# A change to a kernel

A Trainium2 kernel in raw Bass. Each change is traced through the code before it is run; then its result is given, and at the end why.

## The inputs

From the reference program:

~~~python
kernel_name = 'mk_conv_seq_d2_conv_nchw256_8379a1'
_drawn_inputs = setup_inputs
def setup_inputs(seed: int = 0):
    np.random.seed(seed)
    _w = jnp.asarray
    def _rec_inputs():
        import jax
        import jax.numpy as jnp
        _gk = jax.random.key(seed)
        x = -0.0002928 + 1 * jax.random.normal(jax.random.fold_in(_gk, 1), (4, 256, 64, 64), jnp.float32)
        return x
    x = _rec_inputs()
    def _L0_conv_setup():
        import jax, jax.numpy as jnp
        import numpy as np
        from jax import lax
        B, C, H, W = (4, 256, 64, 64)
        DN = ('NCHW', 'OIHW', 'NCHW')
        key = jax.random.key(seed)
        k1, k2, k3, k4, k5 = jax.random.split(key, 5)
        x = jax.random.normal(k1, (B, C, H, W), dtype=jnp.float32)
        w1 = jax.random.normal(k2, (128, C, 7, 7), dtype=jnp.float32) * 0.02
        b1 = jax.random.normal(k3, (128,), dtype=jnp.float32) * 0.02
        w2 = jax.random.normal(k4, (49, 128, 1, 1), dtype=jnp.float32) * 0.02
        b2 = jax.random.normal(k5, (49,), dtype=jnp.float32) * 0.02
        return {'x': x, 'w1': w1, 'b1': b1, 'w2': w2, 'b2': b2}
    _L0_conv_all = _L0_conv_setup()
    _L0_conv_in = {k: v for k, v in _L0_conv_all.items() if k in ('w1', 'b1', 'w2', 'b2', )}
    del _L0_conv_all
    def _L1_conv_setup():
        import jax, jax.numpy as jnp
        import numpy as np
        LN_EPS = 1e-05
        key = jax.random.key(seed)
        k0, k1, k2, k3, k4 = jax.random.split(key, 5)
        B_, F_, H_, T_ = (8, 256, 64, 512)
        S = 32
        x = jax.random.normal(k0, (B_, F_, H_, T_), dtype=jnp.float32)
        A = 0.1 * jax.random.normal(k1, (S, S), dtype=jnp.float32)
        Bvec = 0.1 * jax.random.normal(k2, (S,), dtype=jnp.float32)
        Cmat = 0.1 * jax.random.normal(k3, (S, F_), dtype=jnp.float32)
        D = 0.1 * jax.random.normal(k4, (F_,), dtype=jnp.float32)
        ln_w = jnp.ones((F_,), dtype=jnp.float32)
        ln_b = jnp.zeros((F_,), dtype=jnp.float32)
        return {'x': x, 'A': A, 'Bvec': Bvec, 'Cmat': Cmat, 'D': D, 'ln_w': ln_w, 'ln_b': ln_b}
    _L1_conv_all = _L1_conv_setup()
    _L1_conv_in = {k: v for k, v in _L1_conv_all.items() if k in ('A', 'Bvec', 'Cmat', 'D', 'ln_w', 'ln_b', )}
    del _L1_conv_all
    return {
        "x": x,
        "L0_conv_w1": _L0_conv_in["w1"],
        "L0_conv_b1": _L0_conv_in["b1"],
        "L0_conv_w2": _L0_conv_in["w2"],
        "L0_conv_b2": _L0_conv_in["b2"],
        "L1_conv_A": _L1_conv_in["A"],
        "L1_conv_Bvec": _L1_conv_in["Bvec"],
        "L1_conv_Cmat": _L1_conv_in["Cmat"],
        "L1_conv_D": _L1_conv_in["D"],
        "L1_conv_ln_w": _L1_conv_in["ln_w"],
        "L1_conv_ln_b": _L1_conv_in["ln_b"],
    }
def setup_inputs(seed=0):
    import zlib
    import numpy as np
    out = dict(_drawn_inputs(seed))
    spreads = {'L1_conv_ln_w': (1.0, 0.2), 'L1_conv_ln_b': (0.0, 0.1)}
    factors = {'L0_conv_b1': 8.0, 'L0_conv_b2': 3.067}
    for name, (base, spread) in spreads.items():
        noise = np.random.default_rng([zlib.crc32(name.encode()), seed]).standard_normal(out[name].shape)
        drawn = base * np.exp(spread * noise) if base else spread * noise
        out[name] = jnp.asarray(drawn.astype(out[name].dtype))
    for name, factor in factors.items():
        out[name] = (out[name] * factor).astype(out[name].dtype)
    return out
~~~

## The kernel

This version passes the check below. Parts that the changes do not touch are left out, as marked.

~~~python
from contextlib import ExitStack
import concourse.bass as bass
from concourse import mybir
F32 = mybir.dt.float32
F16 = mybir.dt.float16
U32 = mybir.dt.uint32
ALU = mybir.AluOpType
ACT = mybir.ActivationFunctionType
AX = mybir.AxisListType.X
ABSMAX = bass.bass_isa.ReduceOp.absmax
P = 128
BATCH, CH, HEIGHT, WIDTH = 4, 256, 64, 64
HALVES = CH // P
MID = 128
K7 = 7
TAPS = K7 * K7
ROWS, COLS = HEIGHT // 2, WIDTH // 2
PAD = 3
PROWS, PCOLS = ROWS + 2 * PAD, COLS + 2 * PAD
TILE_ROWS = ROWS // 2
VROWS = TILE_ROWS + 2
UNITS = BATCH * 2
STREAMS = 4 * 2 * K7 + K7
DIRECT = 4 * 2 * K7
TILES = 2 * (ROWS // 4)
BROWS = 4 + 2 * PAD
BANK = 512
LO = 64
STATE = 32
LN_EPS = 1e-5
SEL_TAPS = ((0, 7), (3, 7), (2, 7), (1, 7), (0, 6), (0, 5), (0, 4))
SEL_AT = PAD * COLS + COLS - 1 - PAD
ATT_SCALE = 4096.0
# ... lines 34 to 39 stand in the diff
    with ExitStack() as ctx:
        def sb(name, shape, dt=F32):
            return ctx.enter_context(nc.sbuf_tensor(name, shape, dt))
        def sem(name):
            return ctx.enter_context(nc.semaphore(name))
        xv = x.rearrange("b (h p) (r e) w -> b e h p r w", p=P, e=2)
        ov = out.rearrange("b (h p) (r e) w -> b e h p r w", p=P, e=2)
        id32 = sb("id32", [P, P])
        id16 = sb("id16", [P, P], F16)
        sel = sb("sel", [P, len(SEL_TAPS), (BROWS + 4) * COLS], F16)
        ones = sb("ones", [P, P])
        eps = sb("eps", [P, 1])
        W = sb("W", [P, 2, HALVES, STREAMS, TAPS], F16)
        bias = sb("bias", [P, 1])
        winv = sb("winv", [P, 1])
        yc = sb("yc", [P, HALVES, WIDTH])
        dcol = sb("dcol", [P, HALVES])
        lnw = sb("lnw", [P, HALVES])
        lnb = sb("lnb", [P, HALVES])
        raw = sb("raw", [P, 2, HALVES, PROWS, WIDTH])
        X = sb("X", [P, 2, HALVES, 2, ROWS, PCOLS], F16)
        V = sb("V", [P, 2, 2, HALVES, 2, VROWS, PCOLS], F16)
        raw_in = [sem("raw_in_even"), sem("raw_in_odd")]
        T = sb("T", [P, 2, VROWS, WIDTH])
# ... lines 64 to 66 left out
        with ExitStack() as early:
            def tmp(name, shape, dt=F32):
                return early.enter_context(nc.sbuf_tensor(name, shape, dt))
            def ptmp(name, shape):
                return early.enter_context(nc.psum_tensor(name, shape, F32))
            w1raw = tmp("w1raw", [P, HALVES, P * TAPS])
            wc = tmp("wc", [P, HALVES, K7, K7 * TAPS])
            ut = tmp("ut", [P, HALVES, 2, 2, K7 * TAPS])
            w2raw = tmp("w2raw", [TAPS, MID])
            w2t = tmp("w2t", [MID, MID])
            b1col = tmp("b1col", [MID, 1])
            b2col = tmp("b2col", [P, 1])
            wmax = tmp("wmax", [P, HALVES * K7 + 1])
            wall = tmp("wall", [P, 1])
            wsc = tmp("wsc", [P, 6])
            powA = tmp("powA", [STATE, 2, 2, STATE])
            states = tmp("states", [STATE, WIDTH])
            cm = tmp("cm", [STATE, CH])
            pst = ptmp("pst", [P, 2, BANK])
            pcomp = ptmp("pcomp", [P, 3, 2 * BANK])
        HL = sb("HL", [P, 16, P], F16)
        AT = sb("AT", [P, 2, ROWS + 12, COLS], F16)
        Z = sb("Z", [P, TILE_ROWS, 2, COLS])
        E = sb("E", [P, 16, TAPS])
        st = sb("st", [P, 4, 16])
        XT = sb("XT", [P, 2, TILES, HALVES, P], F16)
        band = sb("band", [P, 2, TILES, BROWS, COLS], F16)
        tg = sb("tg", [P, HALVES, 16, WIDTH])
        o = sb("o", [P, 2, HALVES, 16, WIDTH])
        chs = sb("chs", [P, 2 * BANK])
        rs = sb("rs", [P, 2 * BANK])
        ms = ctx.enter_context(nc.psum_tensor("ms", [P, 2, BANK], F32))
        cv = ctx.enter_context(nc.psum_tensor("cv", [P, 2, BANK], F32))
# ... lines 100 to 106 stand in the diff
        s_comp, s_wcp, s_wmax, s_wall = sem("composite_ready"), sem("composite_copied"), sem("wmax_steps"), sem("wmax_all")
        s_wscale, s_u = sem("wscale_steps"), sem("row_transform_steps")
        w_high, w_low = sem("w_high"), sem("w_low")
        s_bsum, s_bias = sem("bias_summed"), sem("bias_steps")
        s_at, s_pow, s_powc = sem("a_turned"), sem("powers_ready"), sem("powers_copied")
        s_yc, s_ycc = sem("yc_ready"), sem("yc_copied")
        late_cleared = sem("late_cleared")
        cv_zeroed = sem("cv_zeroed")
        amax_part, amax_all, scale_steps = sem("amax_part"), sem("amax_all"), sem("scale_steps")
        xhi, xlo = sem("x_high"), sem("x_low")
        tsum, vhi, vlo = sem("transform_sum"), sem("v_high"), sem("v_low")
        conv_done, z_evac = sem("conv_phase_done"), sem("logits_added")
        lt_ready, soft, exp_done = sem("logits_turned"), sem("softmax_steps"), sem("exp_done")
        hl_hi, ht_ready, at_copy = sem("att_high"), sem("att_turned"), sem("att_copied")
        sel_done, bhi, blo = sem("band_spread"), sem("band_high"), sem("band_low")
        y_done, t_made, gelu_done, o_made = sem("y_done"), sem("t_made"), sem("gelu_done"), sem("o_made")
        os_made, mean_done, d_made = sem("os_made"), sem("mean_done"), sem("centred")
        sq_made, ss_made, var_done = sem("squared"), sem("ss_made"), sem("var_done")
        ln_done, rstd, normed, affine = sem("ln_done"), sem("rstd"), sem("normed"), sem("affine_done")
        out_dma = sem("out_dma")
        xt_done, xt_high, xt_low = sem("x_turned"), sem("x_turned_high"), sem("x_turned_low")
        def weight_parts():
            for part, u in ((0, 0), (4, 3), (3, 2), (1, None), (2, None)):
                for h in range(HALVES):
                    if part == 4:
                        yield (h, DIRECT, K7, wc[:, h, u, :], 3)
                    elif u is None:
                        yield (h, 14 * part, 14, ut[:, h, part - 1], 4)
                    else:
                        yield (h, 14 * part, 14, wc[:, h, u:u + 5:4, :], 3)
# ... lines 137 to 142 left out
        column = lambda a: a.rearrange("(p o) -> p o", o=1)
        block = ctx.enter_context(nc.Block())
        @block.sync
        def _(sp):
# ... lines 147 to 160 left out
            sp.dma_start(w2raw[:, :], w2.rearrange("k m a b -> k (m a b)")).then_inc(s_w2, 16)
            for h in range(HALVES):
                sp.dma_start(w1raw[:, h, :],
                             w1.rearrange("m (h c) a b -> h m (c a b)", h=HALVES)[h]).then_inc(s_w1[h], 16)
# ... lines 165 to 173 left out
        def _(pool):
# ... lines 175 to 177 left out
            def unit(n, par, tail=True, prep=True):
                if tail:
                    m = n - 1
                    for q in range(2):
# ... lines 182 to 184 left out
                        nc.gpsimd.tensor_tensor(chs[:, :], o[:, q, 0].rearrange("p r w -> p (r w)"),
                                                o[:, q, 1].rearrange("p r w -> p (r w)"), ALU.add).then_inc(os_made, 1)
                        pool.wait_ge(sq_made, 4 * m + 2 * q + 2)
                        pool.wait_ge(mean_done, 2 * m + q + 1)
                        nc.gpsimd.tensor_tensor(chs[:, :], tg[:, 0].rearrange("p r w -> p (r w)"),
                                                tg[:, 1].rearrange("p r w -> p (r w)"), ALU.add).then_inc(ss_made, 1)
                if prep:
# ... lines 192 to 194 left out
            def constants():
                for n, t in enumerate((id32, id16)):
# ... lines 197 to 202 left out
                for slot in range(2):
                    for r in (0, PAD + ROWS):
                        nc.gpsimd.memset(raw[:, slot, :, r:r + PAD, :], 0.0).then_inc(s_border, 1)
                for c in (0, PAD + COLS):
                    nc.gpsimd.memset(X[:].rearrange("p l h w r c -> p (l h w r) c")[:, :, c:c + PAD],
                                     0.0).then_inc(s_border, 1)
                    nc.gpsimd.memset(V[:].rearrange("p s l h w r c -> p (s l h w r) c")[:, :, c:c + PAD],
                                     0.0).then_inc(s_border, 1)
                nc.gpsimd.memset(sel[:, :, :], 0.0).then_inc(s_sel, 1)
                for n, base in enumerate((0, -LO)):
                    pool.wait_ge(s_sel, 7 * n + 1)
                    for s, (v0, v1) in enumerate(SEL_TAPS):
                        v = sel[:, s, SEL_AT:SEL_AT + K7 * COLS].rearrange("p (u c) -> p u c", u=K7)[:, :, v0:v1]
                        nc.gpsimd.affine_select(out=v, in_=v, compare_op=ALU.not_equal, fill=1.0, base=base - v0,
                                                pattern=[[-K7, K7], [-1, v1 - v0]],
                                                channel_multiplier=1).then_inc(s_sel, 1)
            constants()
            pool.wait_ge(s_wmax, HALVES * K7 + 1)
            nc.gpsimd.partition_all_reduce(wall[:, :], wmax[:, HALVES * K7:], P, ABSMAX).then_inc(s_wall, 1)
# ... lines 222 to 225 left out
            unit(7, 1, prep=False)
            unit(8, 0, prep=False)
        @block.tensor
        def _(pe):
            def conv(n, first, last, warm=True):
                n_zero = not warm
                for step in range(first, last):
# ... lines 233 to 242 left out
                    if j < 28:
                        h, s = j // 14, j % 14
                        g, v, slot = s // K7, s % K7, p % 2
                        stream = 14 * TRANSFORM[p] + s
                        mov = lambda l, w: V[:, slot, l, h, w, 2 * g:2 * g + TILE_ROWS, v:v + COLS]
                    else:
                        if j == 28:
                            pe.wait_ge(xlo, 2 * n + 2)
                        h, v = (j - 28) // K7, (j - 28) % K7
                        stream = DIRECT + v
                        mov = lambda l, w: X[:, l, h, w, p:ROWS:2, v:v + COLS]
                    for k, (wl, xl) in enumerate(((0, 0), (0, 1), (1, 0))):
                        for w in range(2):
                            ins = pe.matmul(cv[LO * w:LO * w + TAPS, p % 2, :], W[:, wl, h, stream, :], mov(xl, w),
                                            start=(j == 0 and k == 0),
                                            stop=(j == PHASE_STEPS[p] - 1 and k == 2))
                    if j == PHASE_STEPS[p] - 1:
                        ins.then_inc(conv_done, 1)
            def turn_logits(m):
                pe.wait_ge(z_evac, 6 * m + 6)
                for t in range(8):
                    ins = pe.transpose(ms[:, t // 4, (t % 4) * P:(t % 4 + 1) * P],
                                       Z[:, 2 * t:2 * t + 2].rearrange("p a e c -> p (a e c)"), id32[:, :])
# ... lines 266 to 319 left out
            def turn_x(n, par, g, warm=True):
# ... lines 321 to 324 left out
                for t in range(2):
                    for h in range(HALVES):
# ... lines 327 to 329 left out
                        ins = pe.transpose(wk[:, g % 4, c:c + P], rows[:, w:4 * WIDTH:2], id32[:, :])
                ins.then_inc(xt_done, 1)
            def unit(n, par):
# ... lines 333 to 339 left out
                    conv(n, (17, 20)[r > 0] + 2 * max(r - 1, 0), 20 + 2 * r)
                    spread(m, r)
                for y in range(8):
                    conv(n, (38, 42)[y > 0] + 2 * max(y - 1, 0), 42 + 2 * y)
                    apply(m, y)
                conv(n, 56, MEAN_0)
                mean(m, 0)
                conv(n, MEAN_0, VARIANCE_0)
                variance(m, 0)
                conv(n, VARIANCE_0, MEAN_1)
                mean(m, 1)
                conv(n, MEAN_1, VARIANCE_1)
                variance(m, 1)
                conv(n, VARIANCE_1, 84)
                for g in range(8):
                    conv(n, (84, 88)[g > 0] + 2 * max(g - 1, 0), 88 + 2 * g)
# ... lines 356 to 398 stand in the diff
            conv(0, 42, 84, warm=False)
            for g in range(8):
                turn_x(0, 0, g, warm=False)
            conv(0, 84, 140, warm=False)
            pe.wait_ge(s_sel, 15)
            pe.wait_ge(s_const, 2)
            with nc.tensor.Fori(0, UNITS // 2 - 1) as i:
                unit(2 * i + 1, 1)
                unit(2 * i + 2, 0)
            unit(UNITS - 1, 1)
            m = UNITS - 1
            turn_logits(m)
            turn_attention(m, 0)
            turn_attention(m, 1)
            for r in range(BROWS):
                spread(m, r)
# ... lines 415 to 420 left out
        def _(act):
            def v_high(n, par, p, cold=False):
                if not (cold and p < 2):
                    act.wait_ge(conv_done, 4 * n + p - 1)
                for h in range(HALVES):
                    act.wait_ge(tsum, 8 * n + 2 * p + h + 1)
                    nc.scalar.activation(V[:, p % 2, 0, h, :, :, PAD:PAD + COLS],
                                         T[:, h].rearrange("p r (c w) -> p w r c", w=2), ACT.Identity,
                                         scale=sc[:, par, 3:4]).then_inc(vhi, 1)
            def x_high(n, par):
                for h in range(HALVES):
                    nc.scalar.activation(X[:, 0, h, :, :, PAD:PAD + COLS],
                                         raw[:, par, h, PAD:PAD + ROWS, :].rearrange("p r (c w) -> p w r c", w=2),
                                         ACT.Identity, scale=sc[:, par, 3:4]).then_inc(xhi, 1)
# ... lines 435 to 439 left out
            def softmax(m):
# ... lines 441 to 443 left out
                nc.scalar.copy(HL[:, :, 0:TAPS], E[:, :, :]).then_inc(hl_hi, 1)
# ... lines 445 to 459 left out
            def squares(m, q):
                act.wait_ge(o_made, 8 * m + 8)
                if q:
                    act.wait_ge(ss_made, 2 * m + 1)
                for h in range(HALVES):
                    act.wait_ge(d_made, 4 * m + 2 * q + h + 1)
                    nc.scalar.activation(tg[:, h], o[:, q, h], ACT.Square).then_inc(sq_made, 1)
            def finish(m, q):
                if q == 0:
                    act.preload_act_table_set("natural_log_exp_and_others")
                act.wait_ge(var_done, 2 * m + q + 1)
                nc.scalar.activation(rs[:, :], ms[:].rearrange("p a b -> p (a b)"), ACT.Ln,
                                     bias=eps[:, :]).then_inc(ln_done, 1)
                act.wait_ge(ln_done, 2 * m + q + 1)
                nc.scalar.activation(rs[:, :], rs[:, :], ACT.Exp, scale=-0.5).then_inc(rstd, 1)
                for h in range(HALVES):
# ... lines 476 to 487 stand in the diff
                turned_attention(m)
                if conv:
                    v_high(n, par, 1)
                band_high(m)
                gelus(m)
                squares(m, 0)
                if conv:
                    v_high(n, par, 2)
                finish(m, 0)
                squares(m, 1)
                finish(m, 1)
                if conv:
                    turned_x(n, par)
                    v_high(n, par, 3)
                if nxt:
                    prep(n + 1, 1 - par)
            def weights_high(first, last):
                for h, s0, k, src, scale in list(weight_parts())[first:last]:
                    nc.scalar.activation(weight_set(0, h, s0, k), src, ACT.Identity,
                                         scale=wsc[:, scale:scale + 1]).then_inc(w_high, 1)
# ... lines 508 to 528 stand in the diff
            v_high(0, 0, 3)
            prep(1, 1)
            act.wait_ge(late_cleared, 2)
            act.preload_act_table_set("natural_log_exp_and_others")
            with nc.scalar.Fori(0, UNITS // 2 - 1) as i:
                unit(2 * i + 1, 1)
                unit(2 * i + 2, 0)
            unit(7, 1, nxt=False)
# ... lines 537 to 549 stand in the diff
                    nc.vector.scalar_tensor_tensor(
                        out=V[:, p % 2, 1, h, :, :, PAD:PAD + COLS], in0=T[:, h].rearrange("p r (c w) -> p w r c", w=2),
                        scalar=sc[:, par, 3:4], in1=V[:, p % 2, 0, h, :, :, PAD:PAD + COLS],
                        op0=ALU.mult, op1=ALU.subtract).then_inc(vlo, 1)
            def x_low(n, par):
                for h in range(HALVES):
                    dve.wait_ge(xhi, 2 * n + h + 1)
                    nc.vector.scalar_tensor_tensor(
                        out=X[:, 1, h, :, :, PAD:PAD + COLS],
                        in0=raw[:, par, h, PAD:PAD + ROWS, :].rearrange("p r (c w) -> p w r c", w=2),
                        scalar=sc[:, par, 3:4], in1=X[:, 0, h, :, :, PAD:PAD + COLS],
                        op0=ALU.mult, op1=ALU.subtract).then_inc(xlo, 1)
            def scales(n, par, part=0):
                if part != 2:
                    dve.wait_ge(raw_in[par], 16 * (n - par) + 32)
                    for h in range(HALVES):
                        nc.vector.tensor_reduce(amx[:, par, h:h + 1],
                                                raw[:, par, h, PAD:PAD + ROWS, :].rearrange("p r w -> p (r w)"), AX,
                                                ALU.max, apply_absolute_value=True).then_inc(amax_part, 1)
                if part == 1:
                    return
                dve.wait_ge(amax_all, n + 1)
                s = lambda c, k=1: sc[:, par, c:c + k]
                nc.vector.tensor_scalar(s(0), aall[:, par, 0:1], aall[:, par, 1:2], 1e-30, ALU.max,
                                        ALU.max).then_inc(scale_steps, 1)
                dve.wait_ge(scale_steps, 8 * n + 1)
                nc.vector.tensor_scalar(s(1).bitcast(U32), s(0).bitcast(U32), 0x7F800000, None,
                                        ALU.bitwise_and).then_inc(scale_steps, 1)
                dve.wait_ge(scale_steps, 8 * n + 2)
                nc.vector.reciprocal(s(2), s(1)).then_inc(scale_steps, 1)
                nc.vector.tensor_scalar(s(4), s(1), winv[:, :], 2.0 ** -13, ALU.mult, ALU.mult).then_inc(scale_steps, 1)
                nc.vector.tensor_scalar(s(6), s(1), 2.0 ** -13 / ATT_SCALE, None, ALU.mult).then_inc(scale_steps, 1)
                dve.wait_ge(scale_steps, 8 * n + 5)
                nc.vector.tensor_scalar(s(3), s(2), 2.0 ** 13, None, ALU.mult).then_inc(scale_steps, 1)
                nc.vector.tensor_scalar(s(5), s(4), -1.0, None, ALU.mult).then_inc(scale_steps, 1)
                nc.vector.tensor_scalar(s(7, 2), dcol[:, :], s(6), None, ALU.mult).then_inc(scale_steps, 1)
                dve.wait_ge(scale_steps, 8 * n + 8)
# ... lines 587 to 592 left out
            def add_logits(n, par, p, turned=True):
                dve.wait_ge(conv_done, 4 * n + p + 1)
                src = cv[:, p % 2, :].rearrange("p (r c) -> p r c", c=COLS)
                if p < 2:
                    if p == 0 and turned:
                        dve.wait_ge(lt_ready, n)
                    nc.vector.tensor_scalar(Z[:, :, p, :], src, sc[:, par, 4:5], bias[:, :], ALU.mult,
                                            ALU.add).then_inc(z_evac, 1)
                else:
                    dve.wait_ge(z_evac, 6 * n + (2, 4)[p - 2])
                    for e in range(2):
                        k = 5 if p == 3 and e == 1 else 4
                        nc.vector.scalar_tensor_tensor(out=Z[:, :, e, :], in0=src, scalar=sc[:, par, k:k + 1],
                                                       in1=Z[:, :, e, :], op0=ALU.mult, op1=ALU.add).then_inc(z_evac, 1)
            def softmax(m):
                dve.wait_ge(lt_ready, m + 1)
                logits = ms[:].rearrange("p b (i k) -> p (b i) k", k=LO)[:, :, 0:TAPS]
                wide = lambda c: st[:, c, :].unsqueeze(2).broadcast_to([P, 16, TAPS])
                nc.vector.tensor_reduce(st[:, 0, :], logits, AX, ALU.max).then_inc(soft, 1)
# ... lines 612 to 614 left out
                nc.vector.tensor_reduce(st[:, 1, :], E[:, :, :], AX, ALU.add).then_inc(soft, 1)
# ... lines 616 to 622 left out
                nc.vector.tensor_tensor(HL[:, :, LO:LO + TAPS], E[:, :, :], HL[:, :, 0:TAPS],
# ... lines 624 to 629 left out
            def outputs(m, par, q):
                for h in range(HALVES):
                    for w in range(2):
                        y = 4 * q + 2 * h + w
                        dve.wait_ge(y_done, 8 * m + y + 1)
                        nc.vector.scalar_tensor_tensor(
                            out=tg[:, h, :, w:WIDTH:2], in0=wk[:, y % 4, :].rearrange("p (r c) -> p r c", c=COLS),
                            scalar=sc[:, par, 7 + h:8 + h],
                            in1=yc[:, h, w:WIDTH:2].unsqueeze(1).broadcast_to([P, 16, COLS]),
                            op0=ALU.mult, op1=ALU.add).then_inc(t_made, 1)
                for h in range(HALVES):
                    dve.wait_ge(gelu_done, 4 * m + 2 * q + h + 1)
                    for w in range(2):
                        y = 4 * q + 2 * h + w
                        nc.vector.scalar_tensor_tensor(
                            out=o[:, q, h, :, w:WIDTH:2], in0=wk[:, y % 4, :].rearrange("p (r c) -> p r c", c=COLS),
                            scalar=sc[:, par, 6:7], in1=tg[:, h, :, w:WIDTH:2],
                            op0=ALU.mult, op1=ALU.add).then_inc(o_made, 1)
                dve.wait_ge(o_made, 8 * m + 4 * q + 4)
            flat = lambda a: a.rearrange("p r w -> p (r w)")
            def centre(m, q):
                dve.wait_ge(mean_done, 2 * m + q + 1)
                dve.wait_ge(os_made, 2 * m + q + 1)
                for h in range(HALVES):
                    nc.vector.tensor_tensor(flat(o[:, q, h]), flat(o[:, q, h]), ms[:].rearrange("p a b -> p (a b)"),
                                            ALU.subtract).then_inc(d_made, 1)
            def normalise(m, q):
                dve.wait_ge(rstd, 2 * m + q + 1)
                dve.wait_ge(sq_made, 4 * m + 2 * q + 2)
# ... lines 659 to 667 stand in the diff
                softmax(m)
                if conv:
                    v_low(n, par, 1)
                band_low(m)
                if conv:
                    add_logits(n, par, 0)
                outputs(m, 1 - par, 0)
                outputs(m, 1 - par, 1)
                centre(m, 0)
                if conv:
                    v_low(n, par, 2)
                normalise(m, 0)
                centre(m, 1)
                normalise(m, 1)
                if conv:
                    add_logits(n, par, 1)
                    turned_x_low(n, par)
                    v_low(n, par, 3)
                if nxt:
                    scales(n + 1, 1 - par)
                if conv:
                    add_logits(n, par, 2)
                if nxt:
# ... lines 691 to 719 stand in the diff
                nc.vector.tensor_tensor(ut[:, h, 1], ut[:, h, 1], wc[:, h, 1:6:4, :], ALU.subtract).then_inc(s_u, 1)
            def weight_scales():
                dve.wait_ge(s_wall, 1)
                nc.vector.tensor_scalar(wsc[:, 0:1], wall[:, :], 1e-30, None, ALU.max).then_inc(s_wscale, 1)
                dve.wait_ge(s_wscale, 1)
                nc.vector.tensor_scalar(wsc[:, 1:2].bitcast(U32), wsc[:, 0:1].bitcast(U32), 0x7F800000, None,
                                        ALU.bitwise_and).then_inc(s_wscale, 1)
                dve.wait_ge(s_wscale, 2)
                nc.vector.reciprocal(wsc[:, 2:3], wsc[:, 1:2]).then_inc(s_wscale, 1)
                nc.vector.tensor_scalar(winv[:, :], wsc[:, 1:2], 2.0 ** -13, None, ALU.mult).then_inc(s_wscale, 1)
                dve.wait_ge(s_wscale, 4)
                nc.vector.tensor_scalar(wsc[:, 3:4], wsc[:, 2:3], 2.0 ** 13, None, ALU.mult).then_inc(s_wscale, 1)
                nc.vector.tensor_scalar(wsc[:, 4:5], wsc[:, 2:3], 2.0 ** 12, None, ALU.mult).then_inc(s_wscale, 1)
                dve.wait_ge(s_wscale, 6)
            def weights_low(first, last):
                for n, (h, s0, k, src, scale) in list(enumerate(weight_parts()))[first:last]:
                    dve.wait_ge(w_high, n + 1)
                    nc.vector.scalar_tensor_tensor(out=weight_set(1, h, s0, k), in0=src, scalar=wsc[:, scale:scale + 1],
                                                   in1=weight_set(0, h, s0, k), op0=ALU.mult,
                                                   op1=ALU.subtract).then_inc(w_low, 1)
            nc.vector.memset(b2col[:, :], 0.0).then_inc(s_b2z, 1)
            nc.vector.memset(w2t[:, :], 0.0).then_inc(s_w2z, 1)
# ... lines 742 to 772 stand in the diff
            add_logits(0, 0, 1)
            turned_x_low(0, 0)
            v_low(0, 0, 3)
            scales(1, 1)
            add_logits(0, 0, 2)
            prep(1, 1)
            with nc.vector.Fori(0, UNITS // 2 - 1) as i:
                unit(2 * i + 1, 1)
                unit(2 * i + 2, 0)
            unit(7, 1, nxt=False)
            unit(8, 0, conv=False, nxt=False)
_INS = ["x", "L0_conv_w1", "L0_conv_b1", "L0_conv_w2", "L0_conv_b2", "L1_conv_A", "L1_conv_Bvec", "L1_conv_Cmat",
        "L1_conv_D", "L1_conv_ln_w", "L1_conv_ln_b"]
_OUT = (BATCH, CH, HEIGHT, WIDTH)
def kernel(**inputs):
    import numpy as _np
# ... lines 789 to 800 left out
~~~

## The check

Each version is built for the chip and then run in the instruction-level simulator with its race detector on. The run must end, and the outputs must be finite and agree with the reference within bounds. A version can fail by a data race, a semaphore race, a deadlock, NaN or inf, wrong values, a read of memory that it has not written, or a refusal by the build. The simulator fills memory that was never written with NaN and refuses most reads of bytes that still belong to an earlier tile.

## Change 1, to the kernel above

~~~diff
--- before.py
+++ after.py
@@ -34,6 +34,7 @@
 TRANSFORM = (0, 3, 1, 2)
 PHASE_STEPS = (42, 42, 28, 28)
 PHASE_START = (0, 42, 84, 112)
+SCAN_STEPS = 6
 MEAN_0, VARIANCE_0, MEAN_1, VARIANCE_1 = 58, 69, 72, 83
 ROW_PAIRS = {0: (0, 2, ALU.subtract), 1: (1, 2, ALU.add), 2: (2, 1, ALU.subtract), 3: (3, 1, ALU.subtract)}
 def conv_seq_kernel(nc, x, w1, b1, w2, b2, A, Bvec, Cmat, D, ln_w, ln_b, out):
@@ -100,7 +101,7 @@
         wk = ctx.enter_context(nc.psum_tensor("wk", [P, 4, BANK], F32))
         ms16 = ms[:].bitcast(F16)
         s_w1 = [sem("w1_in_0"), sem("w1_in_1")]
-        s_w2, s_scan_in, s_small = sem("w2_in"), sem("scan_in"), sem("small_in")
+        s_w2, s_scan_in, s_bias_in, s_small = sem("w2_in"), sem("scan_in"), sem("biases_in"), sem("small_in")
         s_ident, s_sel, s_const, s_border = sem("ident_set"), sem("select_set"), sem("constants_set"), sem("borders_set")
         s_b2z, s_w2z = sem("b2_cleared"), sem("w2t_cleared")
         s_w2t, s_w2s = sem("w2_turned"), sem("w2t_copied")
@@ -356,43 +357,44 @@
                     turn_x(n, par, g)
                 conv(n, 102, 140)
                 pe.wait_ge(ln_done, 2 * n)
-            def scan_states():
-                pe.wait_ge(s_scan_in, 48)
-                pe.transpose(pst[0:STATE, 0, 0:STATE], powA[:, 0, 0, :], id32[0:STATE, 0:STATE]).then_inc(s_at, 1)
-                for j in range(6):
-                    n = 1 << j
-                    pe.wait_ge(s_powc, 3 * j + 1)
-                    pe.matmul(pst[0:STATE, 0, 0:n], powA[:, j % 2, 1, :], states[:, 0:n], start=True, stop=True)
-                    pe.matmul(pst[0:STATE, 0, 64:96], powA[:, j % 2, 1, :], powA[:, j % 2, 0, :],
-                              start=True, stop=True)
-                    pe.matmul(pst[0:STATE, 0, 128:160], powA[:, j % 2, 0, :], powA[:, j % 2, 1, :],
-                              start=True, stop=True).then_inc(s_pow, 1)
-                pe.wait_ge(s_powc, 19)
-                for h in range(HALVES):
-                    last = pe.matmul(pst[:, 0, h * WIDTH:(h + 1) * WIDTH], cm[:, h * P:(h + 1) * P], states[:, :],
+            def scan_step(j):
+                n = 1 << j
+                pe.wait_ge(s_powc, 3 * j + 1)
+                pe.matmul(pst[0:STATE, 0, 0:n], powA[:, j % 2, 1, :], states[:, 0:n], start=True, stop=True)
+                pe.matmul(pst[0:STATE, 0, 64:96], powA[:, j % 2, 1, :], powA[:, j % 2, 0, :], start=True, stop=True)
+                pe.matmul(pst[0:STATE, 0, 128:160], powA[:, j % 2, 0, :], powA[:, j % 2, 1, :],
+                          start=True, stop=True).then_inc(s_pow, 1)
+            def composite(g):
+                h, u = g // K7, g % K7
+                if u == 0:
+                    pe.wait_ge(s_w1[h], 16)
+                if g >= 3:
+                    pe.wait_ge(s_wcp, g - 2)
+                w1h = w1raw[:, h, :].rearrange("m (c t) -> m t c", t=TAPS)
+                for v in range(K7):
+                    last = pe.matmul(pcomp[:, g % 3, v * P:(v + 1) * P], w1h[:, u * K7 + v, :], w2t[:, :],
                                      start=True, stop=True)
-                last.then_inc(s_yc, 1)
-            def composite():
-                for g in range(HALVES * K7):
-                    h, u = g // K7, g % K7
-                    if u == 0:
-                        pe.wait_ge(s_w1[h], 16)
-                    if g >= 3:
-                        pe.wait_ge(s_wcp, g - 2)
-                    w1h = w1raw[:, h, :].rearrange("m (c t) -> m t c", t=TAPS)
-                    for v in range(K7):
-                        last = pe.matmul(pcomp[:, g % 3, v * P:(v + 1) * P], w1h[:, u * K7 + v, :], w2t[:, :],
-                                         start=True, stop=True)
-                    last.then_inc(s_comp, 1)
+                last.then_inc(s_comp, 1)
             pe.wait_ge(s_ident, 2)
             pe.wait_ge(s_w2, 16)
             pe.transpose(pst[:, 1, 0:TAPS], w2raw[:, :], id32[0:TAPS, 0:TAPS]).then_inc(s_w2t, 1)
-            scan_states()
             pe.wait_ge(s_w2s, 1)
-            pe.wait_ge(s_small, 16 * 9)
+            for g in range(K7):
+                composite(g)
+            pe.wait_ge(s_scan_in, 48)
+            pe.transpose(pst[0:STATE, 0, 0:STATE], powA[:, 0, 0, :], id32[0:STATE, 0:STATE]).then_inc(s_at, 1)
+            for g in range(K7, 2 * K7):
+                composite(g)
+                if g - K7 < SCAN_STEPS:
+                    scan_step(g - K7)
+            pe.wait_ge(s_powc, 3 * SCAN_STEPS + 1)
+            for h in range(HALVES):
+                last = pe.matmul(pst[:, 0, h * WIDTH:(h + 1) * WIDTH], cm[:, h * P:(h + 1) * P], states[:, :],
+                                 start=True, stop=True)
+            last.then_inc(s_yc, 1)
+            pe.wait_ge(s_bias_in, 48)
             pe.matmul(pst[0:TAPS, 1, 0:1], w2t[:, 0:TAPS], b1col[:, :], start=True, stop=True)
             pe.matmul(pst[LO:LO + TAPS, 1, 0:1], w2t[:, 0:TAPS], b1col[:, :], start=True, stop=True).then_inc(s_bsum, 1)
-            composite()
             pe.wait_ge(s_border, 8)
             pe.wait_ge(cv_zeroed, 1)
             conv(0, 0, 42, warm=False)
@@ -476,12 +478,11 @@
                     act.wait_ge(normed, 4 * m + 2 * q + h + 1)
                     nc.scalar.activation(o[:, q, h], o[:, q, h], ACT.Identity, bias=lnb[:, h:h + 1],
                                          scale=lnw[:, h:h + 1]).then_inc(affine, 1)
-            def prep(n, par, cold=False):
+            def prep(n, par):
                 act.wait_ge(scale_steps, 8 * n + 8)
-                if not cold:
-                    act.wait_ge(conv_done, 4 * n - 2)
+                act.wait_ge(conv_done, 4 * n - 2)
                 x_high(n, par)
-                v_high(n, par, 0, cold)
+                v_high(n, par, 0)
             def unit(n, par, conv=True, nxt=True):
                 m = n - 1
                 softmax(m)
@@ -508,21 +509,24 @@
             act.dma_start(powA[:, 0, 0, :], A).then_inc(s_scan_in, 16)
             act.dma_start(states[:, 0:1], column(Bvec)).then_inc(s_scan_in, 16)
             act.dma_start(cm[:, :], Cmat).then_inc(s_scan_in, 16)
-            act.dma_start(b1col[:, :], column(b1)).then_inc(s_small, 16)
+            act.dma_start(b1col[:, :], column(b1)).then_inc(s_bias_in, 16)
             act.wait_ge(s_b2z, 1)
             for p0 in (0, LO):
-                act.dma_start(b2col[p0:p0 + TAPS, :], column(b2)).then_inc(s_small, 16)
+                act.dma_start(b2col[p0:p0 + TAPS, :], column(b2)).then_inc(s_bias_in, 16)
             for dst, src in ((dcol, D), (lnw, ln_w), (lnb, ln_b)):
                 for h in range(HALVES):
                     act.dma_start(dst[:, h:h + 1], column(src[h * P:(h + 1) * P])).then_inc(s_small, 16)
-            act.wait_ge(s_small, 16 * 9)
+            act.wait_ge(s_wscale, 6)
+            weights_high(0, 2)
+            act.wait_ge(scale_steps, 8)
+            v_high(0, 0, 0, cold=True)
+            x_high(0, 0)
+            weights_high(2, 4)
             act.wait_ge(s_const, 2)
-            act.wait_ge(s_wscale, 6)
-            weights_high(0, 4)
-            prep(0, 0, cold=True)
+            act.wait_ge(s_small, 16 * 6)
             act.wait_ge(s_u, 6)
+            v_high(0, 0, 1, cold=True)
             weights_high(4, 10)
-            v_high(0, 0, 1, cold=True)
             v_high(0, 0, 2)
             act.wait_ge(w_low, 10)
             turned_x(0, 0)
@@ -537,13 +541,17 @@
             unit(8, 0, conv=False, nxt=False)
         @block.vector
         def _(dve):
-            def v_low(n, par, p, cold=False):
+            def v_low(n, par, p):
+                transform(n, par, p)
+                v_parts(n, par, p)
+            def transform(n, par, p, cold=False):
                 r0, r1, op = ROW_PAIRS[TRANSFORM[p]]
                 for h in range(HALVES):
                     if not (cold and p == 0):
                         dve.wait_ge(vlo, 8 * n + 2 * p + h - 1)
                     nc.vector.tensor_tensor(T[:, h], raw[:, par, h, r0:r0 + 2 * VROWS - 1:2, :],
                                             raw[:, par, h, r1:r1 + 2 * VROWS - 1:2, :], op).then_inc(tsum, 1)
+            def v_parts(n, par, p):
                 for h in range(HALVES):
                     dve.wait_ge(vhi, 8 * n + 2 * p + h + 1)
                     dve.wait_ge(tsum, 8 * n + 2 * p + h + 1)
@@ -659,9 +667,9 @@
                 for h in range(HALVES):
                     dve.wait_ge(d_made, 4 * m + 2 * q + h + 1)
                     nc.vector.tensor_tensor(flat(o[:, q, h]), flat(o[:, q, h]), rs[:, :], ALU.mult).then_inc(normed, 1)
-            def prep(n, par, cold=False):
+            def prep(n, par):
                 x_low(n, par)
-                v_low(n, par, 0, cold)
+                v_low(n, par, 0)
             def unit(n, par, conv=True, nxt=True):
                 m = n - 1
                 add_logits(m, 1 - par, 3)
@@ -691,29 +699,24 @@
                     prep(n + 1, 1 - par)
                 dve.wait_ge(out_dma, 64 * n)
                 dve.wait_ge(ss_made, 2 * n)
-            def scan_copies():
-                dve.wait_ge(s_at, 1)
-                nc.vector.tensor_copy(powA[:, 0, 1, :], pst[0:STATE, 0, 0:STATE]).then_inc(s_powc, 1)
-                for j in range(6):
-                    n = 1 << j
-                    dve.wait_ge(s_pow, j + 1)
-                    nc.vector.tensor_scalar(states[:, n:2 * n], pst[0:STATE, 0, 0:n], states[:, n - 1:n], None,
-                                            ALU.add).then_inc(s_powc, 1)
-                    nc.vector.tensor_copy(powA[:, (j + 1) % 2, 0, :], pst[0:STATE, 0, 64:96]).then_inc(s_powc, 1)
-                    nc.vector.tensor_copy(powA[:, (j + 1) % 2, 1, :], pst[0:STATE, 0, 128:160]).then_inc(s_powc, 1)
-                    dve.wait_ge(s_powc, 3 * j + 4)
-                dve.wait_ge(s_yc, 1)
-                nc.vector.tensor_copy(yc[:, :, :], pst[:, 0, 0:HALVES * WIDTH].rearrange(
-                    "p (h w) -> p h w", h=HALVES)).then_inc(s_ycc, 1)
-            def composite_copies(h):
-                for g in range(h * K7, h * K7 + K7):
-                    dve.wait_ge(s_comp, g + 1)
-                    nc.vector.tensor_copy(wc[:, h, g % K7, :].rearrange("p (v k) -> p v k", v=K7),
-                                          pcomp[:, g % 3, 0:K7 * P].rearrange("p (v k) -> p v k", v=K7)[:, :, 0:TAPS]
-                                          ).then_inc(s_wcp, 1)
-                    dve.wait_ge(s_wcp, g + 1)
-                    nc.vector.tensor_reduce(wmax[:, g:g + 1], wc[:, h, g % K7, :], AX, ALU.max,
-                                            apply_absolute_value=True).then_inc(s_wmax, 1)
+            def scan_copies(j):
+                n = 1 << j
+                dve.wait_ge(s_pow, j + 1)
+                nc.vector.tensor_scalar(states[:, n:2 * n], pst[0:STATE, 0, 0:n], states[:, n - 1:n], None,
+                                        ALU.add).then_inc(s_powc, 1)
+                nc.vector.tensor_copy(powA[:, (j + 1) % 2, 0, :], pst[0:STATE, 0, 64:96]).then_inc(s_powc, 1)
+                nc.vector.tensor_copy(powA[:, (j + 1) % 2, 1, :], pst[0:STATE, 0, 128:160]).then_inc(s_powc, 1)
+                dve.wait_ge(s_powc, 3 * j + 4)
+            def composite_copy(g):
+                h, u = g // K7, g % K7
+                dve.wait_ge(s_comp, g + 1)
+                nc.vector.tensor_copy(wc[:, h, u, :].rearrange("p (v k) -> p v k", v=K7),
+                                      pcomp[:, g % 3, 0:K7 * P].rearrange("p (v k) -> p v k", v=K7)[:, :, 0:TAPS]
+                                      ).then_inc(s_wcp, 1)
+                dve.wait_ge(s_wcp, g + 1)
+                nc.vector.tensor_reduce(wmax[:, g:g + 1], wc[:, h, u, :], AX, ALU.max,
+                                        apply_absolute_value=True).then_inc(s_wmax, 1)
+            def row_transform(h):
                 nc.vector.tensor_tensor(ut[:, h, 1], wc[:, h, 0:5:4, :], wc[:, h, 2:7:4, :], ALU.add).then_inc(s_u, 1)
                 dve.wait_ge(s_u, 3 * h + 1)
                 nc.vector.tensor_tensor(ut[:, h, 0], ut[:, h, 1], wc[:, h, 1:6:4, :], ALU.add).then_inc(s_u, 1)
@@ -742,31 +745,46 @@
             dve.wait_ge(s_w2z, 1)
             dve.wait_ge(s_w2t, 1)
             nc.vector.tensor_copy(w2t[:, 0:TAPS], pst[:, 1, 0:TAPS]).then_inc(s_w2s, 1)
-            scan_copies()
+            for g in range(K7):
+                composite_copy(g)
+            dve.wait_ge(s_at, 1)
+            nc.vector.tensor_copy(powA[:, 0, 1, :], pst[0:STATE, 0, 0:STATE]).then_inc(s_powc, 1)
+            for g in range(K7, 2 * K7):
+                composite_copy(g)
+                if g - K7 < SCAN_STEPS:
+                    scan_copies(g - K7)
+                if g == 2 * K7 - 3:
+                    scales(0, 0, part=1)
+                if g == 2 * K7 - 2:
+                    nc.vector.memset(cv[:].rearrange("p a b -> p (a b)"), 0.0).then_inc(cv_zeroed, 1)
+            dve.wait_ge(s_wmax, HALVES * K7)
+            nc.vector.tensor_reduce(wmax[:, HALVES * K7:], wmax[:, 0:HALVES * K7], AX, ALU.max).then_inc(s_wmax, 1)
+            dve.wait_ge(s_border, 8)
+            transform(0, 0, 0, cold=True)
+            weight_scales()
+            scales(0, 0, part=2)
+            weights_low(0, 2)
+            v_parts(0, 0, 0)
+            x_low(0, 0)
+            weights_low(2, 4)
+            row_transform(0)
+            row_transform(1)
+            dve.wait_ge(s_yc, 1)
+            nc.vector.tensor_copy(yc[:, :, :], pst[:, 0, 0:HALVES * WIDTH].rearrange(
+                "p (h w) -> p h w", h=HALVES)).then_inc(s_ycc, 1)
             dve.wait_ge(s_bsum, 1)
-            dve.wait_ge(s_small, 16 * 9)
             nc.vector.tensor_copy(bias[:, :], b2col[:, :]).then_inc(s_bias, 1)
             dve.wait_ge(s_bias, 1)
             for p0 in (0, LO):
                 nc.vector.tensor_tensor(bias[p0:p0 + TAPS, :], b2col[p0:p0 + TAPS, :], pst[p0:p0 + TAPS, 1, 0:1],
                                         ALU.add).then_inc(s_bias, 1)
-            composite_copies(0)
-            composite_copies(1)
-            dve.wait_ge(s_wmax, HALVES * K7)
-            nc.vector.tensor_reduce(wmax[:, HALVES * K7:], wmax[:, 0:HALVES * K7], AX, ALU.max).then_inc(s_wmax, 1)
-            scales(0, 0, part=1)
-            nc.vector.memset(cv[:].rearrange("p a b -> p (a b)"), 0.0).then_inc(cv_zeroed, 1)
-            weight_scales()
-            scales(0, 0, part=2)
-            weights_low(0, 4)
-            dve.wait_ge(s_border, 8)
-            prep(0, 0, cold=True)
+            transform(0, 0, 1)
+            v_parts(0, 0, 1)
             weights_low(4, 10)
             dve.wait_ge(w_low, 10)
             nc.vector.memset(HL[:].rearrange("p i k -> p (i k)").bitcast(U32), 0).then_inc(late_cleared, 1)
             nc.vector.memset(AT[:].rearrange("p w r c -> p (w r c)").bitcast(U32), 0).then_inc(late_cleared, 1)
             dve.wait_ge(late_cleared, 2)
-            v_low(0, 0, 1)
             dve.wait_ge(s_bias, 3)
             add_logits(0, 0, 0, turned=False)
             v_low(0, 0, 2)
~~~

### Trace

1. Hunks in order.
   - A: adds `SCAN_STEPS = 6`.
   - B: adds semaphore `s_bias_in`.
   - C (PE): interleaves `composite(g)`, using `pcomp` slot g%3, with `scan_step(j)`, using `pst` bank 0. The bias matmuls (`pst` bank 1) wait on `s_bias_in` 48 instead of `s_small` 144.
   - D (ACT): `prep` loses its cold form.
   - E (ACT): `b1col` and `b2col` DMAs now raise `s_bias_in`; `dcol`, `lnw` and `lnb` DMAs still raise `s_small`. The start-up order changes.
   - F (DVE): `v_low` splits into `transform` and `v_parts`.
   - G (DVE): `prep` loses its cold form.
   - H (DVE): `scan_copies(j)`, `composite_copy(g)` and `row_transform(h)` become per-step.
   - I (DVE): the start-up is reordered, touching `cv`, `yc`, `bias`, `T`, `V`, `X`, `W`. The old line `dve.wait_ge(s_small, 16 * 9)` is gone.

2. Do the PE and DVE loops deadlock? PE runs composites 0 to 6; from g=3 it waits `s_wcp` g-2, so g=3 needs 1 and g=6 needs 4. DVE copies 0 to 6 in the same order.
   PE then waits `s_scan_in` 48 and raises `s_at`; DVE copies `powA[:, 0, 1, :]`, so `s_powc` = 1.
   At g=7 PE needs `s_wcp` 5, then `scan_step(0)` needs `s_powc` 1. DVE copies g=7, then `scan_copies(0)` needs `s_pow` 1 and leaves `s_powc` 4.
   At g=10 `scan_step(3)` needs `s_powc` 10, which three finished steps (1+9) supply. At g=12 `scan_step(5)` needs 16; its copies give 19. PE g=13 needs `s_wcp` 11. The final wait is 3*6+1 = 19. Each wait is met by an earlier item in the other queue.

3. PSUM bank 0 of `pst`: can PE write while DVE reads? `scan_step(j)` waits `s_powc` 3j+1, which needs all three copies of step j-1. DVE reads only after `s_pow` j+1. The `yc` matmuls follow 19, past the last read. These accesses alternate. The three `start=True` matmuls use disjoint columns and do not accumulate further; the Trainium skill's PSUM page says `first_mm` clears bits, not data.

4. `pst` bank 1: the bias matmuls follow `s_w2s` 1, after DVE's copy out of that bank, and DVE reads the result after `s_bsum` 1. `b2col` is read by DVE after `s_bsum`, and PE raised that after `s_bias_in` 48, the sum of all three bias DMAs. That chain covers `b1col` and `b2col`.

5. Is the `cv` memset at g=12 too early? With the `early` stack closed, `ms` takes the two banks of `pst` and `cv` the next two, which are `pcomp` slot 0 if allocation runs in order. Slot 0 serves g=0,3,6,9,12. The memset follows `composite_copy(12)`, which waits `s_wcp` 13 after its copy. PE's g=13 writes slot 1, two other banks. `conv(0, 0, 42)` waits `cv_zeroed` 1. No conflict appears.

6. ACT against DVE at start-up. ACT waits `s_wscale` 6, does `weights_high(0, 2)`, waits `scale_steps` 8, then `v_high(0, 0, 0)` waits `tsum` 1 and 2. DVE issued `transform(0, 0, 0)` before `weight_scales()`. DVE `weights_low(0, 2)` needs `w_high` 1 and 2, `v_parts` needs `vhi` 1 and 2, `x_low` needs `xhi` 1 and 2, and `weights_low(2, 4)` needs `w_high` 3 and 4: the same order as ACT. Then `row_transform` gives `s_u` 6 for ACT.
   `transform(0, 0, 1)` waits `vlo` 1 and 2, raised by `v_parts(0, 0, 0)`, so `T` is free before its rewrite. `v_high(0, 0, 1)` then gets `tsum` 3 and 4. No cycle is found.

7. Raw borders: `transform(0, 0, 0)` reads rows written by Pool's memsets; `dve.wait_ge(s_border, 8)` stands just before it, and 4 + 4 increments reach 8. `scales(0, 0, part=1)` waits `raw_in[0]` 32 and reads interior rows only.

8. The removed waits. Old DVE start-up held `dve.wait_ge(s_small, 16 * 9)`, which ordered DVE after all nine small DMAs, `dcol` among them. Which new line orders DVE after the `dcol` DMAs? `scales(0, 0, part=2)` runs `nc.vector.tensor_scalar(s(7, 2), dcol[:, :], s(6), None, ALU.mult)`. The writer is ACT's `act.dma_start(dst[:, h:h + 1], ...)` raising `s_small`.
   DVE waits on its path to that instruction: `s_w2z`, `s_w2t`, `s_comp`, `s_wcp`, `s_at`, `s_pow`, `s_powc`, `raw_in[0]`, `s_wmax`, `s_border`, `s_wall`, `s_wscale`, `amax_all`, `scale_steps`. None is raised by the `dcol` DMA.

9. Could the order come transitively? PE's printed waits before its signals are `s_ident`, `s_w2`, `s_w2s`, `s_w1`, `s_wcp`, `s_scan_in`, `s_powc`, none of them `s_small`; PE's `s_bias_in` wait covers other buffers and precedes only `s_bsum` and later signals, and DVE awaits none of these before the scales.
   ACT's `act.wait_ge(s_small, 16 * 6)` stands after `act.wait_ge(scale_steps, 8)`, and `scale_steps` 8 includes the completion of the very instruction that reads `dcol`. ACT's wait therefore comes after the read and cannot protect it.
   Pool supplies `s_wall` and `amax_all`. The printed `s_wall` path waits `s_wmax`; lines 222 to 225 are left out and nothing printed ties Pool to `s_small`.

10. Could queue position order it? The `dcol` DMAs are issued on ACT's queue after the bias DMAs. The Trainium skill's DMA page says completion is not FIFO per issuing engine and that only the full semaphore count means the data landed. So neither `s_scan_in` nor `s_bias_in` proves anything for `dcol`. The read and the DMA write of `dcol` stay unordered, even though the small DMA will probably land long before in time.

11. `lnw` and `lnb` are read by ACT in `finish`, after ACT's own `s_small` 96 wait, the total of its six DMAs; that is covered.

12. Ranking: the only fault found is the `dcol` read in `scales(0, 0, part=2)`. It lacks an ordering on every schedule, so the race detector should report it, ahead of any effect on values. The likely arrival of the data makes NaN or stale values improbable. The forecast is a data race on `dcol` between the ACT-queue DMAs and the Vector engine.

Verdict before the run: it fails with a data race (chance of passing: 6 in 100).

### Result

The version failed with a data race.

~~~text
RaceCondition: Single-core race (core 0)
READ(dcol) without proper synchronization with prior op WRITE(dcol) that updates small_in to 16, but this READ only waited on small_in >= 0. The prior op is SDMA packets on HWDGE queue of Activation (qActDynamicHW) engines 0,1,2,3,4,5,6,7,8,9,10,11,12,13,14,15 (#6 on engine 0).
Prior Instruction I-6196 : ACT DMACopy out=[dt.float32@dcol_set:[[2, 128], [1, 1]]] in=[dt.float32@in_L1_conv_D_dram_set:[[1, 128], [1, 1]]] queue=qActDynamicHW mode=Copy oob_is_err=True cce_op=AluOpType.bypass single_packet=False ant_dge_precooked=True  update:S[small_in]+=16
Current Instruction I-6931 : DVE TensorScalarPtr out=[dt.float32@sc_set+7:[[20, 128], [1, 2]]] in=[dt.float32@dcol_set:[[2, 128], [1, 2]], dt.float32@sc_set+6:[[20, 128], [1, 1]]] op0=AluOpType.mult reverse0=False op1=AluOpType.bypass reverse1=False apply_transpose=False is_tensor_scalar_addr=False is_scalar_tensor_tensor=False is_tensor_tensor_scan=False negate_second_output=False  update:S[scale_steps]++1
~~~

## Trying a fix

Step 8 found this, and steps 9 and 10 rule out other orders. READ(`dcol`) is I-6931 in `scales(0, 0, part=2)`; the write is I-6196 with `small_in` at 16. DVE waited for 0. One repair is to have all six remaining small DMAs, 96, awaited by DVE before that call.

~~~diff
--- before.py
+++ after.py
@@ -763,4 +763,5 @@
             transform(0, 0, 0, cold=True)
             weight_scales()
+            dve.wait_ge(s_small, 16 * 6)
             scales(0, 0, part=2)
             weights_low(0, 2)
~~~

The wait asks for the full total of the six DMAs into `dcol`, `lnw` and `lnb`, so both columns of `dcol` have landed before any scale reads them. ACT issues all six before its first wait on `s_wscale`; its only earlier printed wait is `s_b2z`, raised by the DVE at once. No cycle arises. The bias reads are ordered through `s_bsum`. A second fault in the reordered start-up, hidden until now, is the main risk. Chance of passing: 88 in 100.

The patched version passed the check.

The run confirms that the wait for 96 ends the reported race and that no second fault shows; the patched version was not run on a chip. It cures the fault with more order than needed: the scales now also wait for the four `lnw` and `lnb` DMAs, whose buffers no printed line of the Vector engine reads. A semaphore for `dcol` alone, awaited at 32, would order only the two DMAs that the scales need. The rest of the change stays.

## Why change 1 failed

The deciding rule is the Trainium skill's DMA page: data has landed only at the full completion count, and issue order on a queue does not order completions. Before the change, DVE's `dve.wait_ge(s_small, 16 * 9)` stood ahead of the scales. A chip could read stale bytes of `dcol` and spoil `sc`, if those DMAs came late (not run).

The trace in hindsight. The forecast of the race was right. Step 8 decided it by listing the waits left on DVE's path to the read, and step 9 closed the route through ACT. Step 5 rested on a condition, that PSUM is handed out in order. Step 9 left Pool's unseen lines 222 to 225 open, and the message settles that no `small_in` wait reached the read. The patched version passed with one added wait, which bears out the ranking in step 12. That the data "will probably land long before" in step 10 is a guess which no run shows.

To carry over. When start-up work is reordered and a wait on a shared DMA semaphore is removed or split, list every buffer that the old wait covered and find, for each reading engine, a full-count wait that still precedes its first read. That wait may stand on the reading engine, or on another engine whose later signal the reader awaits, as PE's `s_bias_in` wait and `s_bsum` do for `b2col`.
